# A change to a kernel

A Trainium2 kernel in raw Bass. Each change is traced through the code before it is run; then its result is given, and at the end why.

## The inputs

From the reference program:

~~~python
kernel_name = 'mk_dlrm_tower_d1_rec_r8_b8f143'
~~~

The reference program's inputs, by name, type and shape:

~~~text
dense_ctx: float32 [2048, 16]
ids: int32 [2048, 39]
tbl_0: float32 [1000, 32]
tbl_1: float32 [125000, 32]
tbl_2: float32 [12500, 32]
tbl_3: float32 [12500, 32]
tbl_4: float32 [1000, 32]
tbl_5: float32 [1250, 32]
tbl_6: float32 [1000, 32]
tbl_7: float32 [1000, 32]
tbl_8: float32 [12500, 32]
tbl_9: float32 [1000, 32]
tbl_10: float32 [1000, 32]
tbl_11: float32 [1000, 32]
tbl_12: float32 [1250, 32]
tbl_13: float32 [125000, 32]
tbl_14: float32 [1000, 32]
tbl_15: float32 [1000, 32]
tbl_16: float32 [125000, 32]
tbl_17: float32 [1250, 32]
tbl_18: float32 [125000, 32]
tbl_19: float32 [1250, 32]
tbl_20: float32 [1250, 32]
tbl_21: float32 [125000, 32]
tbl_22: float32 [125000, 32]
tbl_23: float32 [12500, 32]
tbl_24: float32 [1000, 32]
tbl_25: float32 [12500, 32]
tbl_26: float32 [1000, 32]
tbl_27: float32 [125000, 32]
tbl_28: float32 [1250, 32]
tbl_29: float32 [1000, 32]
tbl_30: float32 [1000, 32]
tbl_31: float32 [1000, 32]
tbl_32: float32 [1250, 32]
tbl_33: float32 [1000, 32]
tbl_34: float32 [1250, 32]
tbl_35: float32 [1250, 32]
tbl_36: float32 [1250, 32]
tbl_37: float32 [1000, 32]
tbl_38: float32 [12500, 32]
W_top1: float32 [757, 512]
b_top1: float32 [512]
W_top2: float32 [512, 256]
b_top2: float32 [256]
W_top3: float32 [256, 1]
L0_rec_w: float32 [32, 741, 32]
~~~

## The kernel

This version passes the check below.

~~~python
import numpy as np
import concourse.bass as bass
from concourse import mybir
from contextlib import ExitStack
P = 128
F = 39
D = 32
B = 2048
NB = 512
NT = B // NB
TPG = NB // P
C = P // D
NG = -(-F // C)
DENSE = 16
H1, H2 = 512, 256
PAIRS = F * (F - 1) // 2
def fields_in(g):
    return min(C, F - C * g)
def plan():
    units, steps, first_step = [], [], []
    for g in range(NG):
        first_step.append(len(steps))
        start = len(units)
        for gi in range(g + 1):
            js = range(C * g, C * g + fields_in(g))
            for j in js if gi < g else reversed(js):
                if C * gi < j:
                    units.append((g, gi, j))
        for u in range(start, len(units), 2):
            steps.append(list(range(u, min(u + 2, len(units)))))
    first_step.append(len(steps))
    return units, steps, first_step
UNITS, STEPS, FIRST_STEP = plan()
NU, NS = len(UNITS), len(STEPS)
STEP_OF = {u: n for n, us in enumerate(STEPS) for u in us}
UPT = P // C
NZ = -(-(PAIRS + DENSE) // P)
def place_sums():
    free = [(t, v % 4, C * (v // 4)) for t in range(NZ) for v in range(UPT)
            if not (t == NZ - 1 and v % 4 == 0 and C * (v // 4) < DENSE)]
    places, behind_two, behind_three = [], None, None
    for g, gi, j in UNITS:
        n = min(C, j - C * gi)
        if n == 1 and behind_three:
            place, behind_three = behind_three, None
        elif n == 2 and behind_two and behind_two[0] == free[0][0]:
            place, behind_two = behind_two, None
        else:
            place = free.pop(0)
            tile, quad, row = place
            if n == 2:
                behind_two = (tile, quad, row + 2)
            if n == 3 or (n == 2 and fields_in(g) < C):
                behind_three = (tile, quad, row + 3)
                behind_two = behind_two if n == 3 else None
        places.append(place)
    return places
PLACES = place_sums()
WP = 8
NP = NU // WP
SELW = 2 * D - 1
R = 5
assert NU % WP == 0 and NG % R == 0 and NG % 2 == 0
LEAD = 9
SPLIT_LAG = 0
def bring(steps_ahead, chunks_ahead):
    places = {}
    for g in range(2, NG):
        places.setdefault(max(FIRST_STEP[max(g - chunks_ahead, 1)], FIRST_STEP[g] - steps_ahead), []).append(g)
    return places
BRING_FIRST = bring(8, 1)
BRING = bring(LEAD, 2)
def at(t, per_group, n):
    return per_group * t + n
MLP = ([(1, m, k) for m in range(H1 // P) for k in range(NZ)]
       + [(2, m, k) for m in range(H2 // P) for k in range(H1 // P)]
       + [(3, 0, k) for k in range(H2 // P)])
LAYER_INPUTS = {1: NZ, 2: H1 // P, 3: H2 // P}
ITEM = {(1, m): m for m in range(H1 // P)} | {(2, m): H1 // P + m for m in range(H2 // P)} | {(3, 0): H1 // P + H2 // P}
NI = len(ITEM)
def mlp_pieces(batch):
    done = batch * 3 // 2
    return MLP[done:(batch + 1) * 3 // 2]
def last_step_with(gi):
    return max(STEP_OF[u] for u in range(NU) if UNITS[u][1] == gi)
def last_step_of_tile(tile):
    return max(STEP_OF[u] for u in range(NU) if PLACES[u][0] == tile)
def pieces_for(g):
    def needed(x):
        return -(-(STEPS[FIRST_STEP[x + 1] - 1][-1] + 1) // WP) if x >= 0 else 0
    return range(needed(g - 1), needed(g))
def tower(nc, tables, ids, dense, w, w1, b1, w2, b2, w3, sel_in, ident_in, y):
    F32, F32R, I32 = mybir.dt.float32, mybir.dt.float32r, mybir.dt.int32
    ALU, ACT = mybir.AluOpType, mybir.ActivationFunctionType
    IDX_A = 5 * C
    with ExitStack() as ctx:
        def sb(name, shape, dt=F32):
            return ctx.enter_context(nc.sbuf_tensor(name, shape, dt))
        def sem(name):
            return ctx.enter_context(nc.semaphore(name))
        w4 = sb("w4", [P, NU, P], F32R)
        e_rows = sb("e_rows", [P, R, TPG, P])
        eT = sb("eT", [P, NG, NB])
        parts = sb("parts", [P, 2, 2, NB], F32R)
        e4 = sb("e4", [P, 2, C, NB], F32R)
        prod = sb("prod", [P, 4, 2, NB])
        zT = sb("zT", [P, NZ, NB])
        h1 = sb("h1", [P, H1 // P, NB])
        w1s = sb("w1s", [P, NZ, H1])
        w2s = sb("w2s", [P, H1 // P, H2])
        w3s = sb("w3s", [P, H2 // P])
        b1s = sb("b1s", [P, H1 // P])
        b2s = sb("b2s", [P, H2 // P])
        sel = sb("sel", [P, SELW])
        ident = sb("ident", [P, P])
        dense_g = sb("dense_g", [P, TPG, DENSE])
        idx_a = sb("idx_a", [P, IDX_A * TPG], I32)
        idx_b = sb("idx_b", [P, (F - IDX_A) * TPG], I32)
        stage = h1[:, :, :].rearrange("p m n -> p (m n)").rearrange("p (s n) -> p s n", s=2)
        h2 = zT[:, NZ - H2 // P:NZ, :]
        y_sb = h1[0:1, 0, :]
        scratch = nc.dram_tensor("scratch", (2, C, 2, D, NB), F32, kind="Internal").ap()
        u_ps = ctx.enter_context(nc.psum_tensor("u_ps", [P, 2, 2, NB], F32))
        z_ps = ctx.enter_context(nc.psum_tensor("z_ps", [P, 2, NB], F32))
        t_ps = ctx.enter_context(nc.psum_tensor("t_ps", [P, NB], F32))
        m_ps = ctx.enter_context(nc.psum_tensor("m_ps", [P, NB], F32))
        s_const = sem("s_const")
        s_mlpw = sem("s_mlpw")
        s_idxa = sem("s_idxa")
        s_idxb = sem("s_idxb")
        s_dense = sem("s_dense")
        s_rows = [sem(f"s_rows{r}") for r in range(R)]
        s_tp = sem("s_tp")
        s_eh = sem("s_eh")
        s_et = sem("s_et")
        s_el = sem("s_el")
        s_scr = sem("s_scr")
        s_e4 = [sem("s_e40"), sem("s_e41")]
        s_stage = [sem("s_stage0"), sem("s_stage1")]
        s_wh = sem("s_wh")
        s_wl = sem("s_wl")
        s_held = sem("s_held")
        s_pad = sem("s_pad")
        s_u = sem("s_u")
        s_mul = sem("s_mul")
        s_red = sem("s_red")
        s_z = sem("s_z")
        s_zc = sem("s_zc")
        s_m = sem("s_m")
        s_mc = sem("s_mc")
        s_y = sem("s_y")
        ROWS = 16 * TPG
        E4 = 16 * 2
        E4_GROUP = E4 * NG // 2
        def rows_count(g):
            return ROWS * sum(fields_in(x) for x in range(g % R, g + 1, R))
        def rows_group(g):
            return rows_count(NG - R + g % R)
        def e4_count(g):
            return E4 * (g // 2 + 1)
        def hold(eng):
            eng.sem_inc(s_held, 1)
        block = ctx.enter_context(nc.Block())
        @block.gpsimd
        def _(pool):
            def group(t, first):
                for g in range(NG):
                    if g == 0:
                        pool.wait_ge(s_idxa, at(t, 16, 16))
                        hold(pool)
                    if C * g == IDX_A:
                        pool.wait_ge(s_idxb, at(t, 16, 16))
                        hold(pool)
                    if not first or g >= R:
                        pool.wait_ge(s_tp, at(t, NG, g - R + 1))
                        hold(pool)
                    for q in range(fields_in(g)):
                        f = C * g + q
                        idx, col = (idx_a, f * TPG) if f < IDX_A else (idx_b, (f - IDX_A) * TPG)
                        for n in range(TPG):
                            pool.indirect_dma_start(
                                e_rows[:, g % R, n, D * q:D * q + D], None, tables[f],
                                bass.IndirectOffsetOnAxis(ap=idx[:, col + n:col + n + 1], axis=0),
                            ).then_inc(s_rows[g % R], 16)
            group(0, True)
            with pool.Fori(1, NT) as t:
                group(t, False)
        @block.sync
        def _(sp):
            def load_piece(k):
                if k >= NP:
                    return
                if k >= 2:
                    sp.wait_ge(s_wl, k - 1)
                for r in range(4):
                    sp.dma_start(stage[D * r:D * r + D, k % 2, :],
                                 w[:, k * WP * P:(k + 1) * WP * P]).then_inc(s_stage[k % 2], 16)
            def stack_chunk(t, g, first):
                nj = fields_in(g)
                here = scratch[g % 2, 0:nj]
                if not first or g >= 2:
                    sp.wait_ge(s_e4[g % 2], at(t, E4_GROUP, e4_count(g) - E4))
                    hold(sp)
                sp.wait_ge(s_eh, at(t, NG, g + 1))
                hold(sp)
                sp.dma_start(here[:, 0], parts[0:D * nj, g % 2, 0, :].bitcast(F32)).then_inc(s_scr, 16)
                sp.wait_ge(s_el, at(t, NG, g + 1))
                hold(sp)
                sp.dma_start(here[:, 1], parts[0:D * nj, g % 2, 1, :].bitcast(F32)).then_inc(s_scr, 16)
                if not first or g >= 2:
                    sp.wait_ge(s_u, at(t, NS, FIRST_STEP[g - 1] if g >= 2 else FIRST_STEP[NG - 1 + g] - NS))
                    hold(sp)
                sp.wait_ge(s_scr, at(t, 32 * NG, 32 * (g + 1)))
                hold(sp)
                for r in range(2):
                    sp.dma_start(e4[2 * D * r:2 * D * (r + 1), g % 2, 0:nj, :].bitcast(F32),
                                 here.rearrange("j h a n -> (h a) j n")).then_inc(s_e4[g % 2], 16)
            def group(t, first):
                if not first:
                    sp.wait_ge(s_z, at(t, 1, 0))
                    hold(sp)
                    sp.wait_ge(s_tp, at(t, NG, 0))
                    hold(sp)
                dense_rows = dense[0:1] if first else dense[bass.ds(t, 1)]
                idx_rows = ids[0:1] if first else ids[bass.ds(t, 1)]
                next_rows = ids[1:2] if first else ids[bass.ds(t + 1, 1)]
                sp.dma_start(idx_b[:, :], idx_rows[:, :, IDX_A * TPG:].rearrange("t p n -> p (t n)")).then_inc(s_idxb, 16)
                sp.dma_start(dense_g[:, :, :], dense_rows.rearrange("t p n d -> p (t n) d")).then_inc(s_dense, 16)
                for g in range(NG):
                    if first:
                        for k in pieces_for(g):
                            load_piece(k + 2)
                    stack_chunk(t, g, first)
                    if C * (g + 1) == IDX_A:
                        sp.dma_start(idx_a[:, :], next_rows[:, :, 0:IDX_A * TPG].rearrange("t p n -> p (t n)")).then_inc(s_idxa, 16)
            sp.dma_start(idx_a[:, :], ids[0, :, 0:IDX_A * TPG]).then_inc(s_idxa, 16)
            sp.dma_start(ident[:, :], ident_in).then_inc(s_const, 16)
            load_piece(0)
            sp.dma_start(sel[:, :], sel_in).then_inc(s_const, 16)
            load_piece(1)
            group(0, True)
            with sp.Fori(1, NT) as t:
                group(t, False)
            sp.wait_ge(s_idxa, 16 * (NT + 1))
        @block.tensor
        def _(pe):
            def transpose_chunk(t, g, first):
                pe.wait_ge(s_rows[g % R], at(t, rows_group(g), rows_count(g)))
                if not first or g >= 1:
                    pe.wait_ge(s_et, at(t, NG, g))
                n = D * fields_in(g)
                for b in range(TPG):
                    last = nc.tensor.transpose(t_ps[0:n, b * P:b * P + P], e_rows[:, g % R, b, 0:n], ident[:, :])
                last.then_inc(s_tp, 1)
            def interact(t, n, first):
                g = UNITS[STEPS[n][0]][0]
                if n in FIRST_STEP:
                    pe.wait_ge(s_e4[g % 2], at(t, E4_GROUP, e4_count(g)))
                    if first:
                        pe.wait_ge(s_wl, max(pieces_for(g), default=0) + 1)
                if n >= 2:
                    pe.wait_ge(s_mul, at(t, NS, n - 1))
                for i, u in enumerate(STEPS[n]):
                    last = nc.tensor.matmul(u_ps[:, n % 2, i, :], w4[:, u, :], e4[:, g % 2, UNITS[u][2] - C * g, :],
                                            start=True, stop=True)
                last.then_inc(s_u, 1)
            def reduce(t, batch, first):
                pe.wait_ge(s_mul, at(t, NS, batch[-1] + 1))
                for n in batch:
                    for i, u in enumerate(STEPS[n]):
                        tile, quad, row = PLACES[u]
                        opens = (tile, quad) not in [x[:2] for x in PLACES[:u]]
                        closes = (tile, quad) not in [x[:2] for x in PLACES[u + 1:]] and (tile, quad) != (NZ - 1, 0)
                        if tile >= 2 and tile not in [x[0] for x in PLACES[:u]]:
                            pe.wait_ge(s_zc, at(t, NZ, tile - 1))
                        last = nc.tensor.matmul(z_ps[D * quad:D * quad + D, tile % 2, :],
                                                sel[:, D - 1 - row:2 * D - 1 - row], prod[:, n % 4, i, :],
                                                start=opens, stop=closes, skip_group_check=True)
                    last.then_inc(s_red, 1)
            def add_dense(t):
                pe.wait_ge(s_dense, at(t, 16, 16))
                for b in range(TPG):
                    last = nc.tensor.matmul(z_ps[0:DENSE, (NZ - 1) % 2, b * P:b * P + P], dense_g[:, b, :],
                                            ident[:, :], start=False, stop=b == TPG - 1, skip_group_check=True)
                last.then_inc(s_z, 1)
            def mlp_piece(t, layer, m, k):
                if (layer, m, k) == (1, 0, 0):
                    pe.wait_ge(s_mlpw, 16 * 5)
                    pe.wait_ge(s_zc, at(t, NZ, NZ))
                elif k == 0:
                    pe.wait_ge(s_mc, at(t, NI, ITEM[layer, m]))
                stop = k == LAYER_INPUTS[layer] - 1
                if layer == 1:
                    last = nc.tensor.matmul(m_ps[:, :], w1s[:, k, m * P:m * P + P], zT[:, k, :], start=k == 0, stop=stop)
                elif layer == 2:
                    last = nc.tensor.matmul(m_ps[:, :], w2s[:, k, m * P:m * P + P], h1[:, k, :], start=k == 0, stop=stop)
                else:
                    last = nc.tensor.matmul(m_ps[0:1, :], w3s[:, k:k + 1], h2[:, k, :], start=k == 0, stop=stop)
                if stop:
                    last.then_inc(s_m, 1)
            def group(t, first):
                transpose_chunk(t, 0, first)
                transpose_chunk(t, 1, first)
                for n in range(0, NS + 2, 2):
                    for x in range(n, min(n + 2, NS)):
                        for g in (BRING_FIRST if first else BRING).get(x, ()):
                            transpose_chunk(t, g, first)
                        interact(t, x, first)
                    if not first:
                        for piece in mlp_pieces(n // 2):
                            mlp_piece(t - 1, *piece)
                    if n >= 2:
                        reduce(t, range(n - 2, min(n, NS)), first)
                add_dense(t)
            pe.wait_ge(s_const, 32)
            group(0, True)
            with pe.Fori(1, NT) as t:
                group(t, False)
            for piece in MLP:
                mlp_piece(NT - 1, *piece)
        @block.scalar
        def _(act):
            def take_chunk(t, g, first):
                n = D * fields_in(g)
                if not first or g >= 2:
                    act.wait_ge(s_scr, at(t, 32 * NG, 32 * (g - 1)))
                act.wait_ge(s_tp, at(t, NG, g + 1))
                nc.scalar.copy(parts[0:n, g % 2, 0, :], t_ps[0:n, :]).then_inc(s_eh, 1)
                if not first:
                    act.wait_ge(s_mul, at(t, NS, last_step_with(g) + 1 - NS))
                nc.scalar.copy(eT[0:n, g, :], t_ps[0:n, :]).then_inc(s_et, 1)
            def weights_high(k):
                act.wait_ge(s_stage[k % 2], 64 * (k // 2 + 1))
                nc.scalar.copy(w4[:, k * WP:(k + 1) * WP, :].rearrange("p u n -> p (u n)"),
                               stage[:, k % 2, :]).then_inc(s_wh, 1)
            def take_z(t, tile, first):
                if tile < NZ - 1:
                    act.wait_ge(s_red, at(t, NS, last_step_of_tile(tile) + 1))
                else:
                    act.wait_ge(s_z, at(t, 1, 1))
                if not first and tile == 0:
                    act.wait_ge(s_m, at(t - 1, NI, H1 // P))
                nc.scalar.copy(zT[:, tile, :], z_ps[:, tile % 2, :]).then_inc(s_zc, 1)
            def take_mlp(t, layer, m, dst):
                act.wait_ge(s_m, at(t, NI, ITEM[layer, m] + 1))
                if layer == 1:
                    nc.scalar.activation(h1[:, m, :], m_ps[:, :], ACT.Relu, bias=b1s[:, m:m + 1]).then_inc(s_mc, 1)
                elif layer == 2:
                    nc.scalar.activation(h2[:, m, :], m_ps[:, :], ACT.Relu, bias=b2s[:, m:m + 1]).then_inc(s_mc, 1)
                else:
                    nc.scalar.copy(y_sb, m_ps[0:1, :]).then_inc(s_mc, 1)
                    act.wait_ge(s_mc, at(t, NI, NI))
                    act.sem_inc(s_held, 1)
                    act.dma_start(dst, y_sb).then_inc(s_y, 16)
            def group(t, first):
                if first:
                    for k in pieces_for(0):
                        weights_high(k)
                take_chunk(t, 0, first)
                if first:
                    for k in pieces_for(1):
                        weights_high(k)
                take_chunk(t, 1, first)
                for n in range(0, NS + 2, 2):
                    for x in (n, n + 1):
                        for g in (BRING_FIRST if first else BRING).get(x, ()):
                            if first:
                                for k in pieces_for(g):
                                    weights_high(k)
                            take_chunk(t, g, first)
                    if not first:
                        for layer, m, k in mlp_pieces(n // 2):
                            if k == LAYER_INPUTS[layer] - 1:
                                take_mlp(t - 1, layer, m, y[bass.ds(t - 1, 1), :])
                    for tile in range(NZ - 1):
                        if last_step_of_tile(tile) in (n - 2, n - 1):
                            take_z(t, tile, first)
                take_z(t, NZ - 1, first)
                if not first:
                    act.wait_ge(s_y, at(t, 16, 0))
            for dst, src in ((w1s[:, :, :], w1), (w2s[:, :, :], w2), (w3s[:, :], w3), (b1s[:, :], b1), (b2s[:, :], b2)):
                act.dma_start(dst, src).then_inc(s_mlpw, 16)
            group(0, True)
            act.wait_ge(s_mlpw, 16 * 5)
            with act.Fori(1, NT) as t:
                group(t, False)
            for layer, m in ITEM:
                take_mlp(NT - 1, layer, m, y[NT - 1:NT, :])
            act.wait_ge(s_y, 16 * NT)
        @block.vector
        def _(dve):
            def split_chunk(t, g, first):
                n = D * fields_in(g)
                dve.wait_ge(s_et, at(t, NG, g + 1))
                nc.vector.tensor_tensor(parts[0:n, g % 2, 1, :], eT[0:n, g, :], parts[0:n, g % 2, 0, :].bitcast(F32),
                                        ALU.subtract).then_inc(s_el, 1)
            def weights_low(k):
                dve.wait_ge(s_wh, k + 1)
                piece = w4[P // 2:P, k * WP:(k + 1) * WP, :].rearrange("p u n -> p (u n)")
                nc.vector.tensor_tensor(piece, stage[P // 2:P, k % 2, :], piece.bitcast(F32),
                                        ALU.subtract).then_inc(s_wl, 1)
            def multiply(t, n, first):
                dve.wait_ge(s_u, at(t, NS, n + 1))
                if n >= 4:
                    dve.wait_ge(s_red, at(t, NS, n - 3))
                elif n == 0 and not first:
                    dve.wait_ge(s_red, at(t, NS, 0))
                k = len(STEPS[n])
                gi = [UNITS[u][1] for u in STEPS[n]]
                e = eT[:, gi[0]:gi[-1] + 1, :]
                if k == 2 and gi[0] == gi[1]:
                    e = e.broadcast_to([P, 2, NB])
                nc.vector.tensor_tensor(prod[:, n % 4, 0:k, :], u_ps[:, n % 2, 0:k, :], e,
                                        ALU.mult).then_inc(s_mul, 1)
            def group(t, first):
                for g in (0, 1):
                    if first:
                        for k in pieces_for(g):
                            weights_low(k)
                    split_chunk(t, g, first)
                for n in range(NS):
                    for g in (BRING_FIRST if first else BRING).get(n - SPLIT_LAG, ()):
                        if first:
                            for k in pieces_for(g):
                                weights_low(k)
                        split_chunk(t, g, first)
                    multiply(t, n, first)
            nc.vector.memset(eT[D * fields_in(NG - 1):P, NG - 1, :], 0.0).then_inc(s_pad, 1)
            dve.wait_ge(s_pad, 1)
            group(0, True)
            with dve.Fori(1, NT) as t:
                group(t, False)
def kernel(**inputs):
    import numpy as _np
    import concourse.bacc as _bacc
    from concourse import mybir as _mybir
    from concourse.bass_utils import run_bass_kernel_spmd as _run
    nc = _bacc.Bacc("TRN2", target_bir_lowering=False, num_devices=1)
    arrays = {}
    def give(name, a):
        a = _np.ascontiguousarray(a)
        arrays[f"in_{name}_dram"] = a
        return nc.dram_tensor(f"in_{name}_dram", a.shape, _mybir.dt.from_np(a.dtype), kind="ExternalInput").ap()
    tables = [give(f"tbl_{f}", inputs[f"tbl_{f}"]) for f in range(F)]
    ids = _np.asarray(inputs["ids"])
    by_group = ids.reshape(NT, TPG, P, F).transpose(0, 2, 3, 1).reshape(NT, P, F * TPG)
    ids_in = give("ids", _np.concatenate([by_group, _np.zeros_like(by_group[:1])]))
    dense = _np.asarray(inputs["dense_ctx"]).reshape(NT, TPG, P, DENSE).transpose(0, 2, 1, 3)
    dense_in = give("dense", dense)
    w = _np.asarray(inputs["L0_rec_w"])
    w1 = _np.asarray(inputs["W_top1"])
    w_units = _np.zeros((D, NU, C, D), w.dtype)
    w1_rows = _np.zeros((NZ * P, H1), w1.dtype)
    for u, (g, gi, j) in enumerate(UNITS):
        tile, quad, row = PLACES[u]
        for q in range(min(C, j - C * gi)):
            i = C * gi + q
            pair = i * F - i * (i + 1) // 2 + j - i - 1
            w_units[:, u, q, :] = w[:, pair, :]
            w1_rows[tile * P + D * quad + row + q] = w1[pair]
    w1_rows[(NZ - 1) * P:(NZ - 1) * P + DENSE] = w1[PAIRS:]
    w_in = give("w", w_units.reshape(D, NU * P))
    w1_in = give("w1", w1_rows.reshape(NZ, P, H1).transpose(1, 0, 2))
    w2_in = give("w2", _np.asarray(inputs["W_top2"]).reshape(H1 // P, P, H2).transpose(1, 0, 2))
    w3_in = give("w3", _np.asarray(inputs["W_top3"]).reshape(H2 // P, P).T)
    b1_in = give("b1", _np.asarray(inputs["b_top1"]).reshape(H1 // P, P).T)
    b2_in = give("b2", _np.asarray(inputs["b_top2"]).reshape(H2 // P, P).T)
    sel = _np.zeros((P, SELW), _np.float32)
    for p in range(P):
        sel[p, D - 1 + p // D] = 1.0
    sel_in = give("sel", sel)
    ident_in = give("ident", _np.eye(P, dtype=_np.float32))
    y = nc.dram_tensor("out_y_dram", (NT, NB), _mybir.dt.float32, kind="ExternalOutput").ap()
    tower(nc, tables, ids_in, dense_in, w_in, w1_in, b1_in, w2_in, b2_in, w3_in, sel_in, ident_in, y)
    r = _run(nc, [arrays], core_ids=[0])
    return r.results[0]["out_y_dram"].reshape(B, 1)
~~~

## The check

Each version is built for the chip and then run in the instruction-level simulator with its race detector on. The run must end, and the outputs must be finite and agree with the reference within bounds. A version can fail by a data race, a semaphore race, a deadlock, NaN or inf, wrong values, a read of memory that it has not written, or a refusal by the build. The simulator fills memory that was never written with NaN and refuses most reads of bytes that still belong to an earlier tile.

## Change 1, to the kernel above

~~~diff
--- before.py
+++ after.py
@@ -61,15 +61,12 @@
 SELW = 2 * D - 1
 R = 5
 assert NU % WP == 0 and NG % R == 0 and NG % 2 == 0
-LEAD = 9
+SMALL = 3
+STEPS_BEFORE = 8
 SPLIT_LAG = 0
-def bring(steps_ahead, chunks_ahead):
-    places = {}
-    for g in range(2, NG):
-        places.setdefault(max(FIRST_STEP[max(g - chunks_ahead, 1)], FIRST_STEP[g] - steps_ahead), []).append(g)
-    return places
-BRING_FIRST = bring(8, 1)
-BRING = bring(LEAD, 2)
+BRING = {}
+for g in range(2, NG):
+    BRING.setdefault(FIRST_STEP[g - 1] + (0 if g - 1 <= SMALL else STEPS_BEFORE), []).append(g)
 def at(t, per_group, n):
     return per_group * t + n
 MLP = ([(1, m, k) for m in range(H1 // P) for k in range(NZ)]
@@ -85,10 +82,13 @@
     return max(STEP_OF[u] for u in range(NU) if UNITS[u][1] == gi)
 def last_step_of_tile(tile):
     return max(STEP_OF[u] for u in range(NU) if PLACES[u][0] == tile)
-def pieces_for(g):
-    def needed(x):
-        return -(-(STEPS[FIRST_STEP[x + 1] - 1][-1] + 1) // WP) if x >= 0 else 0
-    return range(needed(g - 1), needed(g))
+def pieces_with(g):
+    def until(x):
+        return min(NP, 2 + 3 * x) if x >= 0 else 0
+    assert g + 1 == NG or WP * until(g) > STEPS[FIRST_STEP[g + 2] - 1][-1]
+    return range(until(g - 1), until(g))
+def pieces_until(g):
+    return pieces_with(g - 1).stop if g else 1
 def tower(nc, tables, ids, dense, w, w1, b1, w2, b2, w3, sel_in, ident_in, y):
     F32, F32R, I32 = mybir.dt.float32, mybir.dt.float32r, mybir.dt.int32
     ALU, ACT = mybir.AluOpType, mybir.ActivationFunctionType
@@ -227,10 +227,10 @@
                 sp.dma_start(idx_b[:, :], idx_rows[:, :, IDX_A * TPG:].rearrange("t p n -> p (t n)")).then_inc(s_idxb, 16)
                 sp.dma_start(dense_g[:, :, :], dense_rows.rearrange("t p n d -> p (t n) d")).then_inc(s_dense, 16)
                 for g in range(NG):
+                    stack_chunk(t, g, first)
                     if first:
-                        for k in pieces_for(g):
+                        for k in pieces_with(g):
                             load_piece(k + 2)
-                    stack_chunk(t, g, first)
                     if C * (g + 1) == IDX_A:
                         sp.dma_start(idx_a[:, :], next_rows[:, :, 0:IDX_A * TPG].rearrange("t p n -> p (t n)")).then_inc(s_idxa, 16)
             sp.dma_start(idx_a[:, :], ids[0, :, 0:IDX_A * TPG]).then_inc(s_idxa, 16)
@@ -257,7 +257,7 @@
                 if n in FIRST_STEP:
                     pe.wait_ge(s_e4[g % 2], at(t, E4_GROUP, e4_count(g)))
                     if first:
-                        pe.wait_ge(s_wl, max(pieces_for(g), default=0) + 1)
+                        pe.wait_ge(s_wl, pieces_until(g))
                 if n >= 2:
                     pe.wait_ge(s_mul, at(t, NS, n - 1))
                 for i, u in enumerate(STEPS[n]):
@@ -303,7 +303,7 @@
                 transpose_chunk(t, 1, first)
                 for n in range(0, NS + 2, 2):
                     for x in range(n, min(n + 2, NS)):
-                        for g in (BRING_FIRST if first else BRING).get(x, ()):
+                        for g in BRING.get(x, ()):
                             transpose_chunk(t, g, first)
                         interact(t, x, first)
                     if not first:
@@ -353,21 +353,18 @@
                     act.sem_inc(s_held, 1)
                     act.dma_start(dst, y_sb).then_inc(s_y, 16)
             def group(t, first):
-                if first:
-                    for k in pieces_for(0):
-                        weights_high(k)
-                take_chunk(t, 0, first)
-                if first:
-                    for k in pieces_for(1):
-                        weights_high(k)
-                take_chunk(t, 1, first)
+                for g in (0, 1):
+                    take_chunk(t, g, first)
+                    if first:
+                        for k in pieces_with(g):
+                            weights_high(k)
                 for n in range(0, NS + 2, 2):
                     for x in (n, n + 1):
-                        for g in (BRING_FIRST if first else BRING).get(x, ()):
+                        for g in BRING.get(x, ()):
+                            take_chunk(t, g, first)
                             if first:
-                                for k in pieces_for(g):
+                                for k in pieces_with(g):
                                     weights_high(k)
-                            take_chunk(t, g, first)
                     if not first:
                         for layer, m, k in mlp_pieces(n // 2):
                             if k == LAYER_INPUTS[layer] - 1:
@@ -414,16 +411,16 @@
                                         ALU.mult).then_inc(s_mul, 1)
             def group(t, first):
                 for g in (0, 1):
+                    split_chunk(t, g, first)
                     if first:
-                        for k in pieces_for(g):
+                        for k in pieces_with(g):
                             weights_low(k)
-                    split_chunk(t, g, first)
                 for n in range(NS):
-                    for g in (BRING_FIRST if first else BRING).get(n - SPLIT_LAG, ()):
+                    for g in BRING.get(n - SPLIT_LAG, ()):
+                        split_chunk(t, g, first)
                         if first:
-                            for k in pieces_for(g):
+                            for k in pieces_with(g):
                                 weights_low(k)
-                        split_chunk(t, g, first)
                     multiply(t, n, first)
             nc.vector.memset(eT[D * fields_in(NG - 1):P, NG - 1, :], 0.0).then_inc(s_pad, 1)
             dve.wait_ge(s_pad, 1)
~~~

### Trace

1. Hunks in order.
 - `LEAD` and `bring(...)` give way to one table `BRING`, placed by `FIRST_STEP[g - 1] + (0 or 8)`.
 - `pieces_for` becomes `pieces_with`/`pieces_until`, the schedule of `w4` pieces (`s_stage`, `s_wh`, `s_wl`).
 - sync: `stack_chunk` now comes before the `load_piece` calls.
 - tensor: the `s_wl` wait uses `pieces_until(g)`, and transposes follow the new `BRING`.
 - scalar and vector: chunk work now comes before piece work, and both loops follow the new `BRING` (`t_ps`, `parts`, `eT`, `s_eh`, `s_et`, `s_el`).

2. Numbers. F=39, C=4, NG=10. Units per chunk are 3, 7, 11, 15, 19, 23, 27, 31, 35, 29, so NU=200 and NP=25. Steps per chunk are 2, 4, 6, 8, 10, 12, 14, 16, 18, 15. Hence FIRST_STEP = 0, 2, 6, 12, 20, 30, 42, 56, 72, 90, 105 and NS=105. NZ = ceil(757/128) = 6. NI = 7.

3. Does the new assertion hold, and do the pieces cover the units? `until` gives 2, 5, 8, 11, 14, 17, 20, 23, 25, 25. Times 8 this is 16, 40, 64, 88, 112, 136, 160, 184, 200, against last units of the next chunk 9, 20, 35, 54, 77, 104, 135, 170, 199. All are larger, and g=9 short-circuits before `FIRST_STEP[11]`. `pieces_until(0)` = 1 covers units 0..2, and `pieces_until(9)` = 25 covers everything. The matmul reads of `w4` are ordered by `pe.wait_ge(s_wl, pieces_until(g))`.

4. Can the weight pipeline stall in the first group?
 - Sync does stack 0, loads 2, 3, stack 1, loads 4, 5, 6, stack 2, loads 7, 8, 9. Scalar does take 0, high 0, 1, take 1, high 2, 3, 4.
 - High 4 needs load 4, which follows stack 1. Stack 1 needs `s_eh` 2 and `s_el` 2, and both are produced before pieces 2..4.
 - Load 6 waits `s_wl` 5, which is piece 4, already loadable.
 - At chunk 2 (step 2), high 7 needs load 7 after stack 2. Stack 2 waits `s_u` >= FIRST_STEP[1] = 2, and steps 0 and 1 were issued before.
 - In general BRING[g] >= FIRST_STEP[g-1], so the stack's `s_u` wait is met when vector and scalar stop there.
 The last chunk that loads, g=8, asks for pieces 25 and 26, and those return at once. No stall arises here.

5. Is a stage slot overwritten early? `sp.wait_ge(s_wl, k - 1)` requires piece k-2 to be split before its slot is reloaded. That wait is independent of the move, so the slot is safe.

6. Do `parts`, `t_ps` and `e4` stay ordered? `act.wait_ge(s_scr, ... 32 * (g - 1))` guards `parts`. `pe.wait_ge(s_et, ... g)` guards `t_ps`. The `s_u` wait in `stack_chunk` guards `e4`. None depends on where `BRING` puts the chunk.

7. The new table: chunk 2 at step 2, 3 at 6, 4 at 12, 5 at 20+8=28, 6 at 38, 7 at 50, 8 at 64, 9 at 80. In groups t>=1 the old table had chunk 5 at max(12, 30-9) = 21. So chunk 5 moves from scalar iteration n=20 to n=28. Does any scalar wait between those iterations depend on later tensor work?

8. The candidate is in `take_z`: `if not first and tile == 0: act.wait_ge(s_m, at(t - 1, NI, H1 // P))`. For t=1 that is `s_m` >= 4, meaning all four layer-1 items of group 0. When is tile 0 taken? `place_sums` uses up places as follows:
 - chunk 0: 2 places (n=3, n=2, with n=1 behind three)
 - chunk 1: 4+1 = 5, total 7 (n=2 goes behind two)
 - chunk 2: 8+1+1 = 10, total 17
 - chunk 3: 12+1 = 13, total 30
 - chunk 4: its first two units, 36 and 37, fill 32.
 Unit 37 is in step 20, so `last_step_of_tile(0)` = 20. Scalar takes tile 0 at n=22.

9. When does tensor reach `s_m` = 4? Layer 1 has 4*6 = 24 pieces, and the last is piece 23. `mlp_pieces(batch)` covers batch*3//2 up to (batch+1)*3//2. Batch 15 covers 22 and 23, so piece 23 is issued at n=30. In that iteration tensor first runs `interact(t, 30)` and `interact(t, 31)`, and only then the pieces.

10. Can `interact(1, 30)` proceed while scalar is at n=22? Step 30 is FIRST_STEP[5], so it waits `s_e4[1]` for chunk 5. That needs `stack_chunk(1, 5)`, which waits `s_eh` >= 10+6 = 16. Only `take_chunk(1, 5)` on scalar raises `s_eh` to 16, and scalar reaches it at n=28, after the tile 0 wait of n=22. Vector is held as well: at n=28 `split_chunk(1, 5)` waits `s_et` >= 16, so `s_mul` stops at 105+28, while interact 30 needs 105+29.

11. Is there another route to `s_m` = 4? At n=22 scalar has handled pieces up to 17 (batch 11 is 16, 17), so items 0..2 are out. Piece 18 needs `s_mc` >= 3, which is met, and pieces 18..21 run by n=28. Pieces 22 and 23 stay behind interact 30. The engines' programs are in order, so nothing jumps ahead. In the former order chunk 5 was taken at n=20, before the tile 0 wait, and tensor could pass step 30. The cycle is closed: scalar waits on item 3, tensor waits on chunk 5, chunk 5 waits on scalar.

12. Does the first group end? It skips both the MLP pieces and the `s_m` wait, so t=0 completes and t=1 stops. No timing enters the cycle.

13. Weighing: the piece reordering and memory guards hold. The later bring of chunk 5 creates a cycle that every schedule meets in the first loop trip. No race or wrong value was found before it. The forecast is a deadlock in group t=1.

Verdict before the run: it deadlocks (chance of passing: 3 in 100).

### Result

The version deadlocked.

~~~text
DeadlockException: Deadlock detected!
simulate(): machine quiescent with 7 timeline(s) still parked — deadlock:
  Core 0: PE waits for SP, SP waits for ACT, ACT waits for PE.
  The program has branches, so an instruction said to be still to come may never run.
  Core 0: PE is stuck at I-2538 (RegisterAlu, just before kernel.py:264): s_e41 (Sem116) is 224 and must be >= 256. SP I-1385 (DMACopy, kernel.py:216) adds 16 on each pass of its loop, and SP is stuck in that loop at I-1463; 9 more instructions would add to it.
  Core 0: SP is stuck at I-1463 (EventSemaphore, just before kernel.py:206): s_eh (Sem111) is 15 and must be >= 16. ACT I-3351 (TensorCopy, kernel.py:328) adds 1 on each pass of its loop, and ACT is stuck in that loop at I-3422; 9 more instructions would add to it.
  Core 0: ACT is stuck at I-3422 (TensorCopy, kernel.py:343): s_m (Sem128) is 3 and must be >= 4. PE I-2318 (Matmult, kernel.py:294) adds 1 on each pass of its loop, and PE is stuck in that loop at I-2538; 13 more instructions would add to it.
  Core 0: PL is stuck at I-602 (EventSemaphore, just before kernel.py:181): s_tp (Sem110) is 16 and must be >= 17. PE I-2228 (Matmult, kernel.py:253) adds 1 on each pass of its loop, and PE is stuck in that loop at I-2538; 9 more instructions would add to it.
  Core 0: DVE is stuck at I-4094 (TensorTensor, kernel.py:392): s_et (Sem112) is 15 and must be >= 16. ACT I-3357 (TensorCopy, kernel.py:331) adds 1 on each pass of its loop, and ACT is stuck in that loop at I-3422; 9 more instructions would add to it.
~~~

## Trying a fix

Step 10 found it, with steps 8 and 9: ACT holds `s_m` at 3 of 4, PE `s_e41` at 224 of 256, SP `s_eh` at 15 of 16. `SMALL = 3` delays chunk 5; a repair must bring it before scalar's n=22.

~~~diff
--- before.py
+++ after.py
@@ -62,5 +62,5 @@
 R = 5
 assert NU % WP == 0 and NG % R == 0 and NG % 2 == 0
-SMALL = 3
+SMALL = 4
 STEPS_BEFORE = 8
 SPLIT_LAG = 0
~~~

Chunk 5 now comes at step 20, so scalar takes it before the tile 0 wait at n=22; tensor can pass steps 30 and 31 and issue piece 23. Chunk 6 stays at 38, after that release. In the first group, piece 16 waits for stack 5, whose `s_u` >= 20 needs only steps 0 to 19, and those use pieces already split. A second fault in the later chunks is the remaining risk, but their order precedes each dependent step. Chance of passing: 93 in 100.

The patched version passed the check.

The run confirms that the cycle is gone and no second fault shows; the patched version was not run on a chip. The patch cures the fault and gives up chunk 5's eight-step delay. "must bring it before scalar's n=22" is too strong: within iteration n=22 `take_chunk` precedes `take_z`, so step 22 or 23 would also come before the wait. Taking tile 0 later, after item 3, would be another place to mend.

## Why change 1 failed

The rule comes from the code and the message: each engine's program stops at an unmet wait, so no producer may sit behind a wait that needs it, directly or through other engines. Before the change, the loop's `BRING` put chunk 5 at max(12, 30 - 9) = 21, ahead of the tile 0 wait. The Trainium skill's page on debugging hangs names unsatisfiable semaphore waits as a cause, so a chip would hang too (not run).

The trace in hindsight. The cause is the real one, and steps 7 to 11 decided it.

One side remark is false. Step 4 says "The last chunk that loads, g=8", but `pieces_with(8)` is 23 and 24, so its calls for 25 and 26 load nothing. The last real loads, 22 to 24, belong to g=7. The finding does not rest on it.

The result confirms that t=0 ends and that t=1 stops at the predicted waits. The new weight-piece order stands in the patched version too, which supports steps 3 to 5. No step rested on left-out lines, and the trace named no second fault.

To carry over. When a change moves the iteration in which an engine produces a chunk, list the waits that this engine's program now meets before it, and check whether their producers sit behind a wait that needs that chunk, directly or through other engines. Do this in the steady loop as well as the first group, since here only the loop had the `s_m` wait before tile 0.
